# A change to a kernel

A Trainium2 kernel in Tile. Each change is traced through the code before it is run; then its result is given, and at the end why.

## The inputs

The reference program's inputs, by name, type and shape:

~~~text
x: float32 [1250, 768]
src: int32 [20000]
dst: int32 [20000]
edge_weight1: float32 [20000, 1]
L0_gnn_W_ah: float32 [768, 768]
L0_gnn_b_ah: float32 [768]
L0_gnn_W0: float32 [768, 768]
L0_gnn_a_src0: float32 [4, 192]
L0_gnn_a_dst0: float32 [4, 192]
L0_gnn_b0: float32 [768]
L0_gnn_W1: float32 [768, 768]
L0_gnn_a_src1: float32 [4, 192]
L0_gnn_a_dst1: float32 [4, 192]
L0_gnn_b1: float32 [768]
L0_gnn_W2: float32 [768, 768]
L0_gnn_a_src2: float32 [4, 192]
L0_gnn_a_dst2: float32 [4, 192]
L0_gnn_b2: float32 [768]
L0_gnn_W_out: float32 [2304, 768]
L0_gnn_b_out: float32 [768]
L0_mix_W_qkv: float32 [2304, 768]
L0_mix_W_proj: float32 [768, 768]
L0_mix_b_proj: float32 [768]
L0_ffn_Wd: float32 [64, 768]
L0_ffn_Wg: float32 [4, 64]
L0_ffn_We: float32 [4, 64, 64]
L0_ffn_be: float32 [4, 64]
L0_ffn_Wu: float32 [768, 64]
L0_ffn_gamma: float32 [768]
~~~

## The kernel

This version passes the check below. Parts that the changes do not touch are left out, as marked.

~~~python
from contextlib import ExitStack
import concourse.bass as bass
import concourse.tile as tile
from concourse import mybir
from concourse.masks import make_identity
from concourse._compat import with_exitstack
F32 = mybir.dt.float32
F32R = mybir.dt.float32r
F16 = mybir.dt.float16
BF = mybir.dt.bfloat16
I32 = mybir.dt.int32
AF = mybir.ActivationFunctionType
ALU = mybir.AluOpType
AX = mybir.AxisListType
PSUM = bass.MemoryType.PSUM
DRAM = bass.MemoryType.DRAM
N = 1250
D = 768
KC = 6
NT = 10
P = 128
H = 4
C = 192
CP1 = 193
E = 20000
EP = 125
EG = 160
EB = 4
NTAB = 3
TABF = 3060
NEG = -1e30
HSC = 16384.0
GATE = (0, 0)
EDGE0 = 20.0
EDGEB = 10.2
CHT = [(0, 384), (384, 384), (768, 482)]
CH3 = [(0, 418), (418, 416), (834, 416)]
def rows(t):
    return min(P, N - t * P)
def bcast(ap, parts):
    return bass.AP(tensor=ap.tensor, offset=ap.offset, ap=[[0, parts]] + [list(x) for x in ap.ap])
@with_exitstack
def gps_block(ctx, tc, x, src, dst, W_ah, b_ah, W0, as0, ad0, b0, W1, as1, ad1, b1, W2, as2, ad2, b2,
              W_out, b_out, WqkvT, WprojT, b_proj, WdT, WgT, WeT, be, WuT, gamma, out):
    nc = tc.nc
    V, S, G, T = nc.vector, nc.scalar, nc.gpsimd, nc.tensor
    Ws = [W0, W1, W2]
    a_s = [as0, as1, as2]
    a_d = [ad0, ad1, ad2]
    bs = [b0, b1, b2]
    cp = ctx.enter_context(tc.tile_pool(name="cp", bufs=1))
    dr = ctx.enter_context(tc.tile_pool(name="dr", bufs=1, space=DRAM))
    wp = ctx.enter_context(tc.tile_pool(name="wp", bufs=2))
    wr = ctx.enter_context(tc.tile_pool(name="wr", bufs=1))
    tabs = [dr.tile([4, P, TABF], F32, name=f"tab{i}") for i in range(NTAB)]
    keyD = dr.tile([2, EG, EP], F16, name="keyD")
    maskD = dr.tile([NT, P, N], BF, name="maskD")
    LD = dr.tile([N, N], F32, name="LD")
    x1D = dr.tile([D, N], F32, name="x1D")
    accD = dr.tile([N, D + 16], F32, name="accD")[:, 0:D]
    gacD = dr.tile([N, D], F32, name="gacD")
    rowD = dr.tile([24, N], F32, name="rowD")
    uvD = dr.tile([3, 8, N], F32, name="uvD")
    hD = [dr.tile([N, H, 2, CP1], F16, name=f"hD{l}") for l in range(3)]
    ident = cp.tile([P, P], F32, name="ident")
    make_identity(nc, ident)
    identb = cp.tile([P, P], BF, name="identb")
    V.tensor_copy(identb, ident)
    ones = cp.tile([P, P], F32, name="ones")
    V.memset(ones, 1.0)
    epsc = cp.tile([P, 1], F32, name="epsc")
    V.memset(epsc, 1e-5)
    bahc = cp.tile([P, KC], F32, name="bahc")
    bcol = cp.tile([P, 3, KC], F32, name="bcol")
    bout = cp.tile([P, D], F32, name="bout")
    wa = cp.tile([P, KC, 24], F32, name="wa")
    ssq = cp.tile([P, 12], F32, name="ssq")
    V.memset(ssq, 0.0)
    asd = cp.tile([P, NT, 24], F32, name="asd")
    V.memset(asd, 0.0)
    asd8 = cp.tile([P, NT, 24], F32, name="asd8")
    asd2 = cp.tile([P, NT, 24], F32, name="asd2")
    hsc = cp.tile([P, 3], F32, name="hsc")
    hisc = cp.tile([P, 3], F32, name="hisc")
    self_ = cp.tile([6, 3, P], F32, name="self")
    G.memset(self_, 1.0)
    G.affine_select(out=self_, in_=self_, compare_op=ALU.is_ge, fill=0.0, base=0,
                    pattern=[[128, 3], [1, P]], channel_multiplier=-64)
    G.affine_select(out=self_, in_=self_, compare_op=ALU.is_ge, fill=0.0, base=63,
                    pattern=[[-128, 3], [-1, P]], channel_multiplier=64)
    sel = cp.tile([6, 3, P], F32R, name="sel")
    V.tensor_copy(sel, self_)
    class Weights:
        def __init__(self, ap, c):
            self.c = c
            raw = wr.tile([P, 2304], F32, name="wraw", tag="wraw")
            self.raw = raw
            self.r3 = raw.rearrange("p (c o) -> p c o", c=c)
            nc.sync.dma_start(self.r3, ap)
        def split(self, parts=1, pool=False):
            hi = wp.tile([P, 2304], F32R, name="whi", tag="whi")
            lo = wp.tile([P, 2304], F32R, name="wlo", tag="wlo")
            w = 2304 // parts
            for i in range(parts):
                s_ = slice(i * w, (i + 1) * w)
                S.activation(hi[:, s_], self.raw[:, s_], AF.Copy)
                (G if pool else V).tensor_sub(lo[:, s_], self.raw[:, s_], hi[:, s_])
            self.hi = hi.rearrange("p (c o) -> p c o", c=self.c)
            self.lo = lo.rearrange("p (c o) -> p c o", c=self.c)
            return self
    def wview(W, o0, n):
        return W.rearrange("(c p) o -> p c o", p=P)[:, :, o0:o0 + n]
    def mm3(ps, pairs):
        k = len(pairs)
        for i, (ah, al, bh, bl) in enumerate(pairs):
            T.matmul(ps, ah, bh, start=(i == 0), stop=False)
            T.matmul(ps, ah, bl, start=False, stop=False)
            T.matmul(ps, al, bh, start=False, stop=(i == k - 1))
    class Side:
        def __init__(self):
            self.now = 0.0
            self.credit = 0.0
            self.q = []
        def add(self, gen, after=0.0):
            self.q.append((after, gen))
        def tick(self, pe, own=0.0):
            self.now += pe
            self.credit = min(self.credit + pe - own, 6.0)
            while self.credit > 0 and self.q:
                for i, (after, gen) in enumerate(self.q):
                    if after <= self.now:
                        break
                else:
                    break
                try:
                    r = next(gen)
                    if isinstance(r, tuple):
                        self.q[i] = (r[0], gen)
                    else:
                        self.credit -= r
                except StopIteration:
                    self.q.pop(i)
        def finish(self):
            for _, gen in self.q:
                for _ in gen:
                    pass
            self.q = []
    side = Side()
    es = ExitStack()
    ep = es.enter_context(tc.tile_pool(name="ep", bufs=1, side="right"))
    ep2 = es.enter_context(tc.tile_pool(name="ep2", bufs=3, side="right"))
    pp = ExitStack()
    psm = pp.enter_context(tc.tile_pool(name="psm", bufs=3, space=PSUM))
    pss = pp.enter_context(tc.tile_pool(name="pss", bufs=3, space=PSUM))
    pst = pp.enter_context(tc.tile_pool(name="pst", bufs=2, space=PSUM))
    pa = ExitStack()
    io = pa.enter_context(tc.tile_pool(name="io", bufs=2))
    ap1 = pa.enter_context(tc.tile_pool(name="ap1", bufs=1))
    xh = ap1.tile([P, KC, N], F32R, name="xh")
    xl = ap1.tile([P, KC, N], F32R, name="xl")
    kvbd = ap1.tile([P, KC, P], F32, name="kvbd")
    kse = ap1.tile([P, KC, 6], F32, name="kse")
    kvs = ExitStack()
    kv1 = kvs.enter_context(tc.tile_pool(name="kv1", bufs=1))
    ln1 = kvs.enter_context(tc.tile_pool(name="ln1", bufs=1))
    ln2 = kvs.enter_context(tc.tile_pool(name="ln2", bufs=2))
    lnx = kvs.enter_context(tc.tile_pool(name="lnx", bufs=10))
    def mmtile(name="mm"):
        return psm.tile([P, 512], F32, name=name, tag="mm")
    def sptile(name="sp"):
        return pss.tile([P, 512], F32, name=name, tag="sp")
    def trtile():
        return pst.tile([P, 4, P], F32, name="tr", tag="tr")
    def transp3(src_t, n, c0):
        ps = trtile()
        for c in range(3):
            T.transpose(ps[:, c, :n], src_t[:n, (c0 + c) * P:(c0 + c + 1) * P], ident[:n, :n])
        return ps[:, 0:3, :n]
    srci = ep.tile([EP, EG], I32, name="srci")
    dsti = ep.tile([EP, EG], I32, name="dsti")
    nc.scalar.dma_start(srci, src.rearrange("(p g) -> p g", p=EP))
    nc.scalar.dma_start(dsti, dst.rearrange("(p g) -> p g", p=EP))
    srcf = ep.tile([EP, EG], F32, name="srcf")
    dstf = ep.tile([EP, EG], F32, name="dstf")
    V.tensor_copy(srcf, srci)
    V.tensor_copy(dstf, dsti)
    for i, f in enumerate((srcf, dstf)):
        pk = trtile()
        T.transpose(pk[:, 0, :EP], f[:, 0:P], ident[:EP, :EP])
        T.transpose(pk[:EG - P, 1, :EP], f[:, P:EG], ident[:EP, :EP])
        kT = ep.tile([P, 2, EP], F16, name=f"kT{i}")
# ... lines 192 to 196 left out
    def load_x(t):
        n = rows(t)
        xts[t] = lnx.tile([P, D], F32, name="xt", tag="xt")
        nc.sync.dma_start(xts[t][:n], x[t * P:t * P + n, :])
    for t in range(2):
        load_x(t)
    wk0 = Weights(wview(WqkvT, D, 384), KC)
    for t in range(2, NT):
        load_x(t)
    zt = ep.tile([P, TABF // 4], F32, name="zt")
    G.memset(zt, 0.0)
    zt4 = bass.AP(tensor=zt.tensor, offset=zt.offset, ap=[list(zt.ap[0]), [0, 4], list(zt.ap[1])])
    def zero_table(i, t):
        G.tensor_copy(zt[0:1, 0:1], mvs[0:1, t, 0:1])
        G.memset(zt[0:1, 0:1], 0.0)
        for q in range(4):
            nc.sync.dma_start(tabs[i][q].rearrange("p (a f) -> p a f", a=4), zt4)
    mvs = ln1.tile([P, NT, 2], F32, name="mvs")
    V.memset(mvs, 1.0)
    rsd = ln1.tile([P, NT], F32, name="rsd")
    S.activation(rsd[:, 0:1], epsc, AF.Sqrt)
    def ln_stats(t0, t1):
        for t in range(t0, t1):
            n = rows(t)
            st = ln2.tile([P, 2, 6], F32, name="bnst", tag="bnst")
            V.bn_stats(st[:n, 0], xts[t][:n, 0:384])
            V.bn_stats(st[:n, 1], xts[t][:n, 384:768])
            V.bn_aggr(mvs[:n, t], st[:n])
        S.activation(rsd[:, t0:t1], mvs[:, t0:t1, 1], AF.Sqrt, bias=epsc)
        V.reciprocal(rsd[:, t0:t1], rsd[:, t0:t1])
    def ln_apply(t):
        n = rows(t)
        xn = ln2.tile([P, D], F32, name="xn", tag="xn")
        V.tensor_scalar(xn[:n], xts[t][:n], mvs[:n, t, 0:1], rsd[:n, t:t + 1], op0=ALU.subtract, op1=ALU.mult)
        for c0 in (0, 3):
            ps = transp3(xn, n, c0)
            S.activation(xh[:, c0:c0 + 3, t * P:t * P + n], ps, AF.Copy)
            V.tensor_sub(xl[:, c0:c0 + 3, t * P:t * P + n], ps, xh[:, c0:c0 + 3, t * P:t * P + n])
    ln_stats(0, 2)
    ln_apply(0)
    wk0.split(3)
    ln_apply(1)
    ln_stats(2, 5)
    zero_table(0, 4)
    key = ep.tile([EP, EG], F32, name="key")
    V.scalar_tensor_tensor(key, srcf, float(N), dstf, op0=ALU.mult, op1=ALU.add)
    kw = ep.tile([2, EP], F16, name="kw")
    V.memset(kw, 1.0)
    V.memset(kw[0:1], float(N))
    tri = ep.tile([P, P], F32, name="tri")
    G.memset(tri, 1.0)
    G.affine_select(out=tri, in_=tri, compare_op=ALU.is_ge, fill=257.0, base=0,
                    pattern=[[1, P]], channel_multiplier=-1)
    dmi = ep.tile([EP, 1], I32, name="dmi")
    G.iota(dmi, pattern=[[0, 1]], base=N * N, channel_multiplier=1)
    dmy = ep.tile([EP, 1], F32, name="dmy")
    V.tensor_copy(dmy, dmi)
    enc = ep.tile([EP, EG], F32, name="enc")
    idxf = ep.tile([EP, EG], F32, name="idxf")
    idx = ep.tile([EP, EG], I32, name="idx")
    bef = ep.tile([EP, EG], F32, name="bef")
    scr = ep.tile([EP, EP], BF, name="scr")
    tod = ep.tile([EP, EG], F32, name="tod")
    V.tensor_scalar(tod, key, -1.0, dmy, op0=ALU.mult, op1=ALU.add)
    tflat = [t.rearrange("q p (f o) -> (q p f) o", o=1) for t in tabs]
    def edges():
        kr = None
        for b in range(EG // EB):
            if b % 5 == 0:
                kr = ep2.tile([2, 5 * EB, EP], F16, name="kr")
                nc.sync.dma_start(kr, keyD[:, b * EB:(b + 5) * EB, :])
            pk = sptile("pk")
            kb = pk[:EP, :EB * EP].rearrange("p (g e) -> p g e", g=EB)
            T.matmul(kb, kw, kr[:, (b % 5) * EB:(b % 5 + 1) * EB, :], start=True, stop=True)
            for g in range(EB):
                gg = b * EB + g
                V.scalar_tensor_tensor(scr, kb[:, g], key[:, gg:gg + 1], tri[:EP, :EP], op0=ALU.is_equal,
                                       op1=ALU.mult, accum_out=enc[:, gg:gg + 1])
            if b % 2 == 0:
                continue
            sl = slice((b - 1) * EB, (b + 1) * EB)
            V.tensor_scalar(bef[:, sl], enc[:, sl], 256.0, None, op0=ALU.is_ge)
            V.tensor_mul(idxf[:, sl], tod[:, sl], bef[:, sl])
            V.tensor_add(idxf[:, sl], idxf[:, sl], key[:, sl])
            V.tensor_copy(idx[:, sl], idxf[:, sl])
            for gg in range((b - 1) * EB, (b + 1) * EB):
                G.indirect_dma_start(out=tflat[gg % NTAB],
                                     out_offset=bass.IndirectOffsetOnAxis(ap=idx[:, gg:gg + 1], axis=0),
                                     in_=enc[:, gg:gg + 1], in_offset=None, compute_op=ALU.add)
            yield 3.0
    ln_stats(5, NT)
    for i in (1, 2):
# ... lines 289 to 291 left out
    kt = kv1.tile([P, NT, 384], F32, name="kt")
    vtp = [kv1.tile([P, 3, 129], F32, name=f"vt{i}") for i in range(3)]
    for i in range(3):
        G.memset(vtp[i][:, :, 128:129], 1.0)
    side.now = 12.0
    def k_group(t, w):
        n = rows(t)
        sl = slice(t * P, t * P + n)
        pk = mmtile()
        mm3(pk[:n, :384], [(xh[:, c, sl], xl[:, c, sl], w.hi[:, c], w.lo[:, c]) for c in range(KC)])
        S.activation(kt[:n, t], pk[:n, :384], AF.Relu, scale=-1.0)
        S.activation(kt[:n, t], kt[:n, t], AF.Exp, scale=-1.0)
        side.tick(2.9, 0.5)
        V.scalar_tensor_tensor(kt[:n, t], pk[:n, :384], 1.0, kt[:n, t], op0=ALU.add, op1=ALU.max)
    def kv_group(t, vt, kv3):
        n = rows(t)
        for q in range(3):
            T.matmul(kv3[:, q], kt[:n, t, q * P:(q + 1) * P], vt[:n, q], start=(t == 0 and q == 0),
                     stop=(t == NT - 1 and q == 2), skip_group_check=True)
    def v_groups(w, nxt):
        kvp = sptile("kvp")
        kv3 = kvp[:, :387].rearrange("p (a e) -> p a e", a=3)
        vts = {}
        for t in range(NT):
            n = rows(t)
            sl = slice(t * P, t * P + n)
            pv = mmtile()
            mm3(pv[:n, :384], [(xh[:, c, sl], xl[:, c, sl], w.hi[:, c], w.lo[:, c]) for c in range(KC)])
            vts[t] = vtp[t % 3]
            S.activation(vts[t][:n, :, :128], pv[:n, :384].rearrange("p (a e) -> p a e", a=3), AF.Copy)
            if t:
                kv_group(t - 1, vts.pop(t - 1), kv3)
            if t == 3:
                nxt.split()
            side.tick(3.6, 0.1)
        return lambda: kv_group(NT - 1, vts.pop(NT - 1), kv3), kv3
    def kv_done(half, kv3):
        V.tensor_copy(kvbd[0:64, half * 3:half * 3 + 3, 0:64], kv3[0:64, :, 0:64])
        V.tensor_copy(kvbd[64:128, half * 3:half * 3 + 3, 64:128], kv3[64:128, :, 64:128])
        for q in range(3):
            V.tensor_copy(kse[0:64, half * 3 + q, 2 * q:2 * q + 1], kv3[0:64, q, 128:129])
            V.tensor_copy(kse[64:128, half * 3 + q, 2 * q + 1:2 * q + 2], kv3[64:128, q, 128:129])
    side.add(edges())
    for t in range(NT):
        if t == 0:
            wv0 = Weights(wview(WqkvT, 2 * D, 384), KC)
        k_group(t, wk0)
        if t + 2 < NT:
            ln_apply(t + 2)
        if t == 7:
            wv0.split()
    wk1 = Weights(wview(WqkvT, D + 384, 384), KC)
    last_kv, kv3 = v_groups(wv0, wk1)
    wv1 = Weights(wview(WqkvT, 2 * D + 384, 384), KC)
    for t in range(NT):
        k_group(t, wk1)
# ... lines 348 to 360 left out
    x1p = x1s.enter_context(tc.tile_pool(name="x1p", bufs=2))
    x1q = x1s.enter_context(tc.tile_pool(name="x1q", bufs=1))
    xfw = x1s.enter_context(tc.tile_pool(name="xfw", bufs=4))
    ms = ExitStack()
    mp2 = ms.enter_context(tc.tile_pool(name="mp2", bufs=2, side="right"))
    mp4 = ms.enter_context(tc.tile_pool(name="mp4", bufs=4, side="right"))
# ... lines 367 to 371 left out
    gid = cp.tile([P, P], F32, name="gid")
    def tables():
        cnts = {}
        for j in range(NT + 3):
            if j < NT:
                n = rows(j)
                cnt = mp4.tile([P, N], F32, name="cnt", tag="cnt")
# ... lines 379 to 390 left out
            ng = mp2.tile([P, N], BF, name="ng", tag="ng")
# ... lines 392 to 395 left out
            mst = mp2.tile([P, NT, P], BF, name="mst", tag="mst")
            for t0, t1 in ((0, 5), (5, 9), (9, 10)):
                pt = pst.tile([P, 8, P], BF, name="trb", tag="tr")
# ... lines 399 to 408 left out
    def attention_prep():
        yield from tables()
        ms.close()
        for l in range(3):
            yield from maxima(l)
    abs_ = {}
    raws = {}
    for l in range(3):
        for sd, a in enumerate((a_s[l], a_d[l])):
            abs_[l, sd] = x1q.tile([P, D], F32, name=f"ab{l}{sd}")
            nc.sync.dma_start(abs_[l, sd], bcast(a.rearrange("h c -> (h c)"), P))
    def fold_load(c):
        for l in range(3):
            raws[l, c] = xfw.tile([P, D], F32, name="xfw", tag="xfw")
            nc.sync.dma_start(raws[l, c], Ws[l][c * P:(c + 1) * P, :])
    def fold_vectors(c):
        for l in range(3):
            w = raws.pop((l, c))
            for sd in range(2):
                for h in range(H):
                    col = l * 8 + sd * 4 + h
                    asc = xfw.tile([P, C], BF, name="asc", tag="asc")
                    V.tensor_tensor_reduce(asc, w[:, h * C:(h + 1) * C], abs_[l, sd][:, h * C:(h + 1) * C],
                                           op0=ALU.mult, op1=ALU.add, scale=1.0, scalar=0.0,
                                           accum_out=wa[:, c, col:col + 1])
    fold_load(0)
    pr = [sptile(f"pr{i}") for i in range(3)]
    wh1 = Weights(wview(W_ah, 384, 384), KC)
    wq0 = None
    rows_todo = []
    for ct in range(KC):
        w = (wh0, wh1)[ct // 3]
        cc = ct % 3
        x1 = x1p.tile([P, N], F32, name="x1", tag="x1")
        if ct + 1 < KC:
            fold_load(ct + 1)
        fold_vectors(ct)
        for i, (n0, nn) in enumerate(CH3):
            ps = mmtile()
            mm3(ps[:, :nn], [(w.hi[:, c, cc * P:(cc + 1) * P], w.lo[:, c, cc * P:(cc + 1) * P],
                              xh[:, c, n0:n0 + nn], xl[:, c, n0:n0 + nn]) for c in range(KC)])
            S.activation(x1[:, n0:n0 + nn], ps[:, :nn], AF.Relu, bias=bahc[:, ct:ct + 1])
            if rows_todo:
                rows_todo.pop(0)()
            side.tick(3.8)
        def row_product(i, ct=ct, x1=x1):
            n0, nn = CH3[i]
            T.matmul(pr[i][:24, :nn], wa[:, ct], x1[:, n0:n0 + nn], start=(ct == 0), stop=(ct == KC - 1))
        rows_todo += [lambda i=i, f=row_product: f(i) for i in range(3)]
        nc.sync.dma_start(x1D[ct * P:(ct + 1) * P, :], x1)
        sq = x1q.tile([P, N], BF, name="sq", tag="sq")
        S.activation(sq, x1, AF.Square, accum_out=ssq[:, ct:ct + 1])
        if ct == 0:
            wh1.split()
            wq0 = Weights(wview(WqkvT, 0, 384), KC)
        if ct == 4:
            wq0.split()
    for f in rows_todo:
        f()
    rowt = x1q.tile([24, N], F32, name="rowt")
    for i, (n0, nn) in enumerate(CH3):
        V.tensor_copy(rowt[:, n0:n0 + nn], pr[i][:24, :nn])
    nc.sync.dma_start(rowD, rowt)
    def columns():
        for t in range(NT):
            n = rows(t)
            ps = trtile()
            T.transpose(ps[:n, 0, :24], rowt[:, t * P:t * P + n], ident[:24, :24])
            V.tensor_copy(asd[:n, t], ps[:n, 0, :24])
        V.tensor_scalar(asd8, asd, 0.8, None, op0=ALU.mult)
        V.tensor_scalar(asd2, asd, 0.2, None, op0=ALU.mult)
    columns()
    x1s.close()
    mps = {}
    def maxima(l):
        if 1 not in mps:
            side_ms = ExitStack()
            mps[0] = side_ms
            mps[1] = side_ms.enter_context(tc.tile_pool(name="mp1", bufs=1, side="right"))
            mps[2] = side_ms.enter_context(tc.tile_pool(name="mp2b", bufs=2, side="right"))
        mp1, mp2b = mps[1], mps[2]
        asb = mp1.tile([P, H, N], F32, name="asb", tag="asb")
        for h in range(H):
            nc.sync.dma_start(asb[:, h], bcast(rowD[l * 8 + h, :], P))
        mx = mp2b.tile([P, NT, H], F32, name="mx", tag="mx")
        V.memset(mx, 0.0)
        mks = {}
        for t in range(NT + 1):
            if t < NT:
                mks[t] = mp2b.tile([P, N], BF, name="mk", tag="mk")
# ... lines 499 to 504 left out
            for h in range(H):
                sc = mp1.tile([P, N], BF, name="msc", tag="msc")
# ... lines 507 to 511 left out
        V.scalar_tensor_tensor(mx, mx, 0.2, mx, op0=ALU.mult, op1=ALU.max)
        uv = mp2b.tile([P, NT, 8], F32, name="uv", tag="uv")
# ... lines 514 to 516 left out
        for t0 in (0, 4, 8):
# ... lines 518 to 522 left out
            uvr = mp2b.tile([8, 512], F32, name="uvr", tag="uvr")
# ... lines 524 to 527 left out
    q1 = qs.enter_context(tc.tile_pool(name="q1", bufs=1))
    q2 = qs.enter_context(tc.tile_pool(name="q2", bufs=2))
    q5 = qs.enter_context(tc.tile_pool(name="q5", bufs=5))
    bprow = q1.tile([P, D], F32, name="bprow")
    nc.sync.dma_start(bprow, bcast(b_proj, P))
    mq = {}
    def fold_kv(half):
        wpr = wr.tile([P, 2304], F32, name="wraw", tag="wraw")
        w3 = wpr.rearrange("p (c o) -> p c o", c=3)
        nc.sync.dma_start(w3, WprojT.rearrange("(c p) o -> p c o", p=P)[:, half * 3:half * 3 + 3, :])
        yield 0
        mh = wp.tile([P, 2304], F32R, name="whi", tag="whi").rearrange("p (c o) -> p c o", c=3)
        ml = wp.tile([P, 2304], F32R, name="wlo", tag="wlo").rearrange("p (c o) -> p c o", c=3)
        mq[half] = (mh, ml)
        kvTs = []
        for cc in range(3):
            ps = trtile()
            T.transpose(ps[:, 0], kvbd[:, half * 3 + cc], ident)
            kvTs.append(q2.tile([P, P], F32, name="kvT", tag="kvT"))
            V.tensor_copy(kvTs[-1], ps[:, 0])
            yield 0
            for o in range(2):
                osl = slice(o * 384, (o + 1) * 384)
                pm = mmtile()
                T.matmul(pm[:, :384], kvTs[cc], w3[:, cc, osl], start=True, stop=True)
                S.activation(mh[:, cc, osl], pm[:, :384], AF.Copy)
                V.tensor_sub(ml[:, cc, osl], pm[:, :384], mh[:, cc, osl])
                yield 0
    def q_groups(half, ci, wq):
        n0, nn = CHT[ci]
        qts = []
        for cc in range(3):
            ps = mmtile()
            mm3(ps[:, :nn], [(wq.hi[:, c, cc * P:(cc + 1) * P], wq.lo[:, c, cc * P:(cc + 1) * P],
                              xh[:, c, n0:n0 + nn], xl[:, c, n0:n0 + nn]) for c in range(KC)])
            qt = q5.tile([P, 482], F32, name="qt", tag="qt")
            qts.append(qt)
            S.activation(qt[:, :nn], ps[:, :nn], AF.Relu, scale=-1.0)
            S.activation(qt[:, :nn], qt[:, :nn], AF.Exp, scale=-1.0)
            yield nn / 128.0, 0.5
            V.scalar_tensor_tensor(qt[:, :nn], ps[:, :nn], 1.0, qt[:, :nn], op0=ALU.add, op1=ALU.max)
        pd = sptile("pd")
        for cc in range(3):
            T.matmul(pd[:6, :nn], kse[:, half * 3 + cc], qts[cc][:, :nn], start=(cc == 0), stop=(cc == 2))
        dn = q1.tile([6, 482], F32, name="dn", tag="dn")
        dh = q1.tile([6, 482], F32R, name="dh", tag="dh")
        dl = q1.tile([6, 482], F32R, name="dl", tag="dl")
        V.tensor_scalar(dn[:, :nn], pd[:6, :nn], 1e-6, None, op0=ALU.add)
        V.reciprocal(dn[:, :nn], dn[:, :nn])
        S.activation(dh[:, :nn], dn[:, :nn], AF.Copy)
        V.tensor_sub(dl[:, :nn], dn[:, :nn], dh[:, :nn])
        qh = q2.tile([P, 3, 482], F32R, name="qh", tag="qh")
        ql = q2.tile([P, 3, 482], F32R, name="ql", tag="ql")
        yield 2.0, 4.0
        for cc in range(3):
            pb = sptile("pb")
            T.matmul(pb[:, :nn], sel[:, cc], dh[:, :nn], start=True, stop=False)
            T.matmul(pb[:, :nn], sel[:, cc], dl[:, :nn], start=False, stop=True)
            V.tensor_mul(qts[cc][:, :nn], pb[:, :nn], qts[cc][:, :nn])
            S.activation(qh[:, cc, :nn], qts[cc][:, :nn], AF.Copy)
            V.tensor_sub(ql[:, cc, :nn], qts[cc][:, :nn], qh[:, cc, :nn])
        mq[half, ci] = (qh, ql)
        if (half, ci) == GATE:
            V.tensor_copy(gid[0:1, 0:1], ql[0:1, 2, 0:1])
            V.tensor_copy(gid, ident)
            side.add(attention_prep())
        yield 1.2, 3.0
    xadd = {}
    def mix_groups(half, ci):
        n0, nn = CHT[ci]
        qh, ql = mq.pop((half, ci))
        mh, ml = mq[half]
        for t in range(n0 // P, (n0 + nn + P - 1) // P):
            n = rows(t)
            sl = slice(t * P, t * P + n)
            qsl = slice(t * P - n0, t * P - n0 + n)
            st = io.tile([P, D], F32, name="st", tag="st")
            for o in range(2):
                osl = slice(o * 384, (o + 1) * 384)
                po = mmtile()
                mm3(po[:n, :384], [(qh[:, cc, qsl], ql[:, cc, qsl], mh[:, cc, osl], ml[:, cc, osl])
                                   for cc in range(3)])
                yield 1.45, 0.5 if half == 0 else 0.0
                if half == 0:
                    V.tensor_add(st[:n, osl], po[:n, :384], bprow[:n, osl])
                else:
                    S.activation(st[:n, osl], po[:n, :384], AF.Copy)
            if half == 0:
                nc.sync.dma_start(accD[sl, :], st[:n])
                G.dma_start(accD[sl, :], x[sl, :], accum_op=ALU.add)
            else:
                G.dma_start(accD[sl, :], st[:n], accum_op=ALU.add)
    def run(*gens):
        gens = list(gens)
        while gens:
            for g in list(gens):
                try:
                    pe, own = next(g)
                    side.tick(pe, own)
                except StopIteration:
                    gens.remove(g)
    def small(gen):
        for _ in gen:
            yield 0.6, 0.3
    fk0 = fold_kv(0)
    next(fk0)
    run(q_groups(0, 0, wq0))
    run(q_groups(0, 1, wq0), small(fk0))
    wq1 = Weights(wview(WqkvT, 384, 384), KC)
    run(mix_groups(0, 0))
    run(q_groups(0, 2, wq0))
    run(mix_groups(0, 1))
    wq1.split()
    run(q_groups(1, 0, wq1), mix_groups(0, 2))
    fk1 = fold_kv(1)
    next(fk1)
    run(q_groups(1, 1, wq1), small(fk1))
    wf = [Weights(wview(Ws[0], 0, 384), KC)]
    run(mix_groups(1, 0))
    run(q_groups(1, 2, wq1))
    run(mix_groups(1, 1))
    run(mix_groups(1, 2))
    qs.close()
    pa.close()
    fs = ExitStack()
    f1 = fs.enter_context(tc.tile_pool(name="f1", bufs=1))
    f2 = fs.enter_context(tc.tile_pool(name="f2", bufs=2))
    xch = f1.tile([P, KC, N], F32R, name="xch")
    xcl = f1.tile([P, KC, N], F32R, name="xcl")
    for c in range(KC):
        xc = f2.tile([P, N], F32, name="xc", tag="xc")
        nc.sync.dma_start(xc, x1D[c * P:(c + 1) * P, :])
        S.activation(xch[:, c], xc, AF.Copy)
        V.tensor_sub(xcl[:, c], xc, xch[:, c])
    def norm(w, l, half):
        sq = f1.tile([P, 2304], BF, name="wsq", tag="wsq")
        S.activation(sq, w.raw, AF.Square, accum_out=ssq[:, 6 + 2 * l + half:7 + 2 * l + half])
    def scale(l):
        pb = trtile()
        T.matmul(pb[:, 0, :12], ones, ssq, start=True, stop=True)
        nb = f2.tile([P, 4], F32, name="nb", tag="nb")
        V.reduce_sum(nb[:, 0:1], pb[:, 0, 0:6], axis=AX.X)
        V.reduce_sum(nb[:, 1:2], pb[:, 0, 6 + 2 * l:8 + 2 * l], axis=AX.X)
        V.tensor_scalar(nb[:, 0:2], nb[:, 0:2], 1e-30, None, op0=ALU.max)
        S.activation(nb[:, 0:2], nb[:, 0:2], AF.Sqrt)
        V.scalar_tensor_tensor(hisc[:, l:l + 1], nb[:, 0:1], 1.0 / HSC, nb[:, 1:2], op0=ALU.mult, op1=ALU.mult)
        V.reciprocal(hsc[:, l:l + 1], hisc[:, l:l + 1])
    def feat_groups(l, half, w):
        hds = hD[l].rearrange("n (g h) a c -> n g h a c", g=2)
        for t in range(NT):
            n = rows(t)
            sl = slice(t * P, t * P + n)
            ps = mmtile()
            mm3(ps[:n, :384], [(xch[:, c, sl], xcl[:, c, sl], w.hi[:, c], w.lo[:, c]) for c in range(KC)])
            yield 2.9, 0.7
            if half == 0 and t == 0:
                scale(l)
            ht = f2.tile([P, 2, 2, CP1], F16, name="ht", tag="ht")
            G.memset(ht[:, :, 0, C:CP1], 1.0)
            G.memset(ht[:, :, 1, C:CP1], 0.0)
            p3 = ps[:n, :384].rearrange("p (h c) -> p h c", h=2)
            S.activation(ht[:n, :, 0, :C], p3, AF.Copy, scale=hsc[:n, l:l + 1])
            V.scalar_tensor_tensor(ht[:n, :, 1, :C], p3, hsc[:n, l:l + 1],
                                   ht[:n, :, 0, :C], op0=ALU.mult, op1=ALU.subtract)
            nc.sync.dma_start(hds[sl, half], ht[:n])
    norm(wf[0], 0, 0)
    wf[0].split()
    wf.append(Weights(wview(Ws[0], 384, 384), KC))
    norm(wf[1], 0, 1)
    wf[1].split()
    for l in range(3):
        for half in range(2):
            i = 2 * l + half
            if i + 2 < 6:
                l2, h2 = divmod(i + 2, 2)
                wf.append(Weights(wview(Ws[l2], h2 * 384, 384), KC))
            run(feat_groups(l, half, wf[i]))
            if i + 2 < 6:
                norm(wf[i + 2], l2, h2)
                wf[i + 2].split()
    side.finish()
    fs.close()
    if 0 in mps:
        mps[0].close()
    pp.close()
    ho2 = ctx.enter_context(tc.tile_pool(name="ho2", bufs=2))
    bs_ = ExitStack()
    hp2 = bs_.enter_context(tc.tile_pool(name="hp2", bufs=2))
    hp4 = bs_.enter_context(tc.tile_pool(name="hp4", bufs=4))
    psm = bs_.enter_context(tc.tile_pool(name="psmB", bufs=2, space=PSUM))
    pst = bs_.enter_context(tc.tile_pool(name="pstB", bufs=1, space=PSUM))
    agp = bs_.enter_context(tc.tile_pool(name="agp", bufs=5, space=PSUM))
    NH = 12
    NG = NH * NT
    hss, ubs, vbs, wts, phs, pls, ags, outs = {}, {}, {}, {}, {}, {}, {}, {}
    def load_head(hd):
        l, h = divmod(hd, H)
        hs = hp2.tile([P, NT, 2, CP1], F16, name="hs", tag="hs")
        nc.sync.dma_start(hs[:, 0:9], hD[l][0:9 * P, h].rearrange("(t p) a c -> p t a c", p=P))
        nc.sync.dma_start(hs[:98, 9], hD[l][9 * P:N, h])
        hss[hd] = hs
        ubs[hd] = hp2.tile([P, N], F32, name="ub", tag="ub")
        vbs[hd] = hp2.tile([P, N], F32, name="vb", tag="vb")
        nc.sync.dma_start(ubs[hd], bcast(uvD[l, h, :], P))
        nc.sync.dma_start(vbs[hd], bcast(uvD[l, 4 + h, :], P))
    def col(hd):
        l, h = divmod(hd, H)
        return l * 8 + h
    def st_w(g):
        if g >= NG:
            return
        hd, j = divmod(g, NT)
        n = rows(j)
        c = col(hd)
        wts[g] = hp4.tile([P, N], F32, name="wt", tag="wt")
        V.scalar_tensor_tensor(wts[g][:n], ubs[hd][:n], asd8[:n, j, c:c + 1], vbs[hd][:n], op0=ALU.add, op1=ALU.max)
        G.dma_start(wts[g][:n], LD[j * P:j * P + n, :], accum_op=ALU.add)
    pfs = {}
    def st_p(g):
        if g >= NG:
            return
        hd, j = divmod(g, NT)
        n = rows(j)
        c = col(hd)
        wt = wts.pop(g)
        pf = hp2.tile([P, N], F32, name="pf", tag="pf")
        phs[g] = hp2.tile([P, N], F16, name="ph", tag="ph")
        S.activation(pf[:n], wt[:n], AF.Exp, bias=asd2[:n, j, c:c + 1])
        S.activation(phs[g][:n], wt[:n], AF.Exp, bias=asd2[:n, j, c:c + 1])
        pfs[g] = pf
    def st_l(g):
        if g >= NG:
            return
        hd, j = divmod(g, NT)
        n = rows(j)
        pls[g] = hp2.tile([P, N], F16, name="pl", tag="pl")
        V.tensor_sub(pls[g][:n], pfs.pop(g)[:n], phs[g][:n])
    def st_a(g):
        hd, j = divmod(g, NT)
        n = rows(j)
        if j == 0:
            ags[hd] = [agp.tile([P, 2, 256], F32, name="ag", tag="ag") for _ in range(5)]
        ph, pl, hs = phs.pop(g), pls.pop(g), hss[hd]
        for t in range(NT):
            m = rows(t)
            o = ags[hd][t // 2][:m, t % 2]
            dsl = slice(t * P, t * P + m)
            T.matmul(o[:, :CP1], ph[:n, dsl], hs[:n, j, 0], start=(j == 0 and t % 2 == 0), stop=False,
                     skip_group_check=True)
            T.matmul(o[:, :C], ph[:n, dsl], hs[:n, j, 1, :C], start=False, stop=False, skip_group_check=True)
            T.matmul(o[:, :CP1], pl[:n, dsl], hs[:n, j, 0], start=False, stop=(j == NT - 1),
                     skip_group_check=True)
    def evac(hd):
# ... lines 781 to 783 left out
        if h % 2 == 0:
            outs[hd // 2] = ho2.tile([P, NT, 2 * C], F32, name="outp", tag="outp")
        outp = outs[hd // 2]
        rs = hp2.tile([P, NT], F32, name="rs", tag="rs")
# ... lines 788 to 796 left out
        for t in range(NT):
# ... lines 798 to 801 left out
            else:
                V.tensor_scalar(o, ag[t // 2][:m, t % 2, :C], rs[:m, t:t + 1], None, op0=ALU.mult)
    def wo_view(pi):
        return W_out.rearrange("(c p) o -> p c o", p=P)[:, pi * 3:pi * 3 + 3, :]
    wos = {}
    nts = {}
    def node_tile(pi, t, pst_, pool):
        n = rows(t)
        l, q = divmod(pi, 2)
        ps = pst_.tile([P, 4, P], F32, name="tr", tag="tr")
        for c in range(3):
            T.transpose(ps[:, c, :n], outs[pi][:n, t, c * P:(c + 1) * P], ident[:n, :n])
        nf = pool.tile([P, 3, P], F32, name="nf", tag="nf")
        nh = pool.tile([P, 3, P], F32R, name="nh", tag="nh")
        nl = pool.tile([P, 3, P], F32R, name="nl", tag="nl")
# ... lines 817 to 821 left out
    def out_product(pi, t, o, psm_):
        n = rows(t)
        nh, nl = nts[pi, t]
        w = wos[pi]
        osl = slice(o * 384, (o + 1) * 384)
        po = psm_.tile([P, 512], F32, name="mm", tag="mm")
        mm3(po[:n, :384], [(nh[:, c, :n], nl[:, c, :n], w.hi[:, c, osl], w.lo[:, c, osl]) for c in range(3)])
        return po
    def project(pi):
        sts = {}
        node_tile(pi, 0, pst, ho2)
        yield
        for t in range(NT):
            n = rows(t)
            sl = slice(t * P, t * P + n)
            st = hp2.tile([P, D], F32, name="st", tag="st")
            for o in range(2):
                osl = slice(o * 384, (o + 1) * 384)
                po = out_product(pi, t, o, psm)
                if o == 0 and t + 1 < NT:
                    node_tile(pi, t + 1, pst, ho2)
                yield
                if pi == 0:
                    V.tensor_add(st[:n, osl], po[:n, :384], bout[:n, osl])
                else:
                    S.activation(st[:n, osl], po[:n, :384], AF.Copy)
            nts.pop((pi, t))
            if pi == 0:
                nc.sync.dma_start(gacD[sl, :], st[:n])
            else:
                G.dma_start(gacD[sl, :], st[:n], accum_op=ALU.add)
        outs.pop(pi)
    fill = iter(())
    load_head(0)
    for g in range(3):
        st_w(g)
    st_p(0)
    st_l(0)
    for g in range(NG):
        hd, j = divmod(g, NT)
        pi = hd // 2
        if j == 0 and hd:
            evac(hd - 1)
        if j == 2 and hd + 1 < NH:
            load_head(hd + 1)
        if hd % 2 == 0 and j == 0 and pi:
            fill = project(pi - 1)
        st_w(g + 3)
        st_p(g + 1)
        if j == 0 and hd:
            next(fill, None)
        if j == 0 and hd and hd % 2 == 0:
            next(fill, None)
        st_a(g)
        next(fill, None)
        st_l(g + 1)
        if hd % 2 == 0 and j == 4:
            wos[pi] = Weights(wo_view(pi), 3)
        if hd % 2 == 1 and j == 6:
            wos[pi].split()
    for _ in fill:
        pass
    evac(NH - 1)
    bs_.close()
    tp1 = ctx.enter_context(tc.tile_pool(name="tp1", bufs=1))
    tp2 = ctx.enter_context(tc.tile_pool(name="tp2", bufs=2))
    gb = tp1.tile([64, D], F32, name="gb")
    nc.sync.dma_start(gb, bcast(gamma, 64))
    wu = tp1.tile([64, D], F32, name="wu")
    nc.sync.dma_start(wu, WuT)
    V.tensor_mul(wu, wu, gb)
    wd = tp1.tile([P, KC, 64], F32, name="wd")
    nc.sync.dma_start(wd, WdT.rearrange("(c p) r -> p c r", p=P))
    wx = tp1.tile([65, 324], F32, name="wx")
# ... lines 896 to 900 left out
    prio = tp1.tile([P, 4], F32, name="prio")
    for e in range(4):
        V.memset(prio[:, e:e + 1], float(4 - e))
    tokm = tp1.tile([P, 1], F32, name="tokm")
    V.memset(tokm, 1.0)
    V.memset(tokm[0:5], 0.0)
    tp5 = ctx.enter_context(tc.tile_pool(name="tp5", bufs=6))
    psm = ctx.enter_context(tc.tile_pool(name="psmT", bufs=4, space=PSUM))
    pst = ctx.enter_context(tc.tile_pool(name="pstT", bufs=4, space=PSUM))
    gts, xrs, ys, pos, mvt, yns, yTs, tTs, fls = {}, {}, {}, {}, {}, {}, {}, {}, {}
    def trT():
        return pst.tile([P, 4, P], F32, name="tr", tag="tr")
    def mmT():
        return psm.tile([P, 512], F32, name="mm", tag="mm")
    def t_load(t):
        if t >= NT:
            return
        n = rows(t)
        gts[t] = tp2.tile([P, D], F32, name="gt", tag="gt")
        nc.sync.dma_start(gts[t][:n], gacD[t * P:t * P + n, :])
        xrs[t] = tp2.tile([P, D], F32, name="xr", tag="xr")
        nc.sync.dma_start(xrs[t][:n], accD[t * P:t * P + n, :])
    def t_sum(t):
        n = rows(t)
        y = tp5.tile([P, D], F32, name="y", tag="y")
# ... lines 926 to 931 left out
        st = tp2.tile([P, 2, 6], F32, name="bnst", tag="bnst")
        V.bn_stats(st[:n, 0], y[:n, 0:384])
        V.bn_stats(st[:n, 1], y[:n, 384:768])
        mvt[t] = tp2.tile([P, 2], F32, name="bnmv", tag="bnmv")
        V.bn_aggr(mvt[t][:n], st[:n])
    def t_norm(t):
        n = rows(t)
        mv = mvt.pop(t)
        rs = tp2.tile([P, 1], F32, name="bnrs", tag="bnrs")
        S.activation(rs[:n], mv[:n, 1:2], AF.Sqrt, bias=epsc[:n])
        V.reciprocal(rs[:n], rs[:n])
        yns[t] = tp2.tile([P, D], F32, name="yn", tag="yn")
        V.tensor_scalar(yns[t][:n], ys[t][:n], mv[:n, 0:1], rs[:n], op0=ALU.subtract, op1=ALU.mult)
    def t_transpose(t):
        n = rows(t)
        yn = yns.pop(t)
        yT = tp2.tile([P, KC, P], F32, name="yT", tag="yT")
        for c0 in (0, 3):
            ps = trT()
            for c in range(3):
                T.transpose(ps[:, c, :n], yn[:n, (c0 + c) * P:(c0 + c + 1) * P], ident[:n, :n])
            S.activation(yT[:, c0:c0 + 3, :n], ps[:, 0:3, :n], AF.Copy)
        yTs[t] = yT
    def t_down(t):
        n = rows(t)
        yT = yTs.pop(t)
        pg = mmT()
        for c in range(KC):
            T.matmul(pg[:64, :n], wd[:, c], yT[:, c, :n], start=(c == 0), stop=(c == KC - 1))
        tT = tp2.tile([65, P], F32, name="tT", tag="tT")
        G.memset(tT[64:65], 1.0)
        S.activation(tT[:64, :n], pg[:64, :n], AF.Gelu)
        tTs[t] = tT
    def t_experts(t):
# ... lines 966 to 969 left out
        mxl = tp2.tile([P, 1], F32, name="mxl", tag="mxl")
        V.reduce_max(mxl[:n], lg, axis=AX.X)
        nm = tp2.tile([P, 1], F32, name="nm", tag="nm")
        V.tensor_scalar(nm[:n], mxl[:n], -1.0, None, op0=ALU.mult)
        ex = tp2.tile([P, 4], F32, name="ex", tag="ex")
        se = tp2.tile([P, 1], F32, name="se", tag="se")
        S.activation(ex[:n], lg, AF.Exp, bias=nm[:n], accum_out=se[:n])
        oh = tp2.tile([P, 4], F32, name="oh", tag="oh")
        V.scalar_tensor_tensor(oh[:n], lg, mxl[:n], prio[:n], op0=ALU.is_equal, op1=ALU.mult)
        mp_ = tp2.tile([P, 1], F32, name="mpr", tag="mpr")
        V.reduce_max(mp_[:n], oh[:n], axis=AX.X)
        fl = tp2.tile([P, 64], F32, name="fl", tag="fl")
# ... lines 982 to 990 left out
    def t_full(t):
        n = rows(t)
        p2 = trT()
        T.transpose(p2[:64, 0, :n], fls.pop(t)[:n], ident[:n, :n])
        fT = tp2.tile([64, P], F32, name="fT", tag="fT")
        V.tensor_copy(fT[:, :n], p2[:64, 0, :n])
        fls[t] = fT
    def t_up(t):
        n = rows(t)
        fT = fls.pop(t)
        y = ys.pop(t)
        ot = tp2.tile([P, D], F32, name="ot", tag="ot")
        for o in range(2):
            osl = slice(o * 384, (o + 1) * 384)
            po = mmT()
            T.matmul(po[:n, :384], fT[:, :n], wu[:, osl], start=True, stop=True)
            V.tensor_add(ot[:n, osl], po[:n, :384], y[:n, osl])
        nc.sync.dma_start(out[t * P:t * P + n, :], ot[:n])
# ... lines 1009 to 1032 left out
_INS = ['x', 'src', 'dst', 'L0_gnn_W_ah', 'L0_gnn_b_ah', 'L0_gnn_W0', 'L0_gnn_a_src0', 'L0_gnn_a_dst0', 'L0_gnn_b0',
# ... lines 1034 to 1036 left out
_OUTS = [((1250, 768), 'float32')]
def _layout(inputs):
    import numpy as np
    i = {k: np.asarray(v) for k, v in inputs.items()}
    i['WqkvT'] = i['L0_mix_W_qkv'].T
    i['WprojT'] = i['L0_mix_W_proj'].T
    i['WdT'] = i['L0_ffn_Wd'].T
    i['WgT'] = i['L0_ffn_Wg'].T
    i['WeT'] = i['L0_ffn_We'].transpose(2, 0, 1).reshape(64, 256)
    i['be'] = i['L0_ffn_be'].reshape(256)
    i['WuT'] = i['L0_ffn_Wu'].T
    return {k: np.ascontiguousarray(i[k]) for k in _INS}
def kernel(**inputs):
# ... lines 1050 to 1057 left out
    for name in _INS:
        a = laid[name]
        arrays[f"in_{name}_dram"] = a
        args.append(nc.dram_tensor(f"in_{name}_dram", a.shape, _mybir.dt.from_np(a.dtype), kind="ExternalInput").ap())
    for i, (shape, dtype) in enumerate(_OUTS):
        dt = _mybir.dt.from_np(_np.dtype(dtype))
        args.append(nc.dram_tensor(f"out_{i}_dram", shape, dt, kind="ExternalOutput").ap())
# ... lines 1065 to 1069 left out
~~~

## The check

Each version is built for the chip and then run in the instruction-level simulator with its race detector on. The run must end, and the outputs must be finite and agree with the reference within bounds. A version can fail by a data race, a semaphore race, a deadlock, NaN or inf, wrong values, a read of memory that it has not written, or a refusal by the build. The simulator fills memory that was never written with NaN and refuses most reads of bytes that still belong to an earlier tile. Tile gives a tile its slot at its first write; tiles of one tag take their slots in the order in which the code first writes them, while other ready work may be reordered; a deadlock over slots is found when the kernel is built. The race detector takes semaphore waits and drains, with what follows from them, as order. Queue order serves between TensorE's matmuls and transposes, except in the row-tile case below; on another engine it does not order a compute instruction's write after an earlier compute instruction's read, whatever the distance. It also counts as data races, when nothing orders them, two engines on one PSUM bank and 32-partition quadrant, reads included; two matmuls from different row tiles of one tiling mode into one bank and quadrant; and two Pool instructions in which different Q7 cores both read or both write the same 16 partitions, the cores being counted from each operand's start partition. A wait on an engine's compute instruction covers its earlier compute instructions. Most reads of SBUF or PSUM bytes last written under another tensor's name are refused, padding included.

## Change 1, to the kernel above

~~~diff
--- before.py
+++ after.py
@@ -30,11 +30,10 @@
 TABF = 3060
 NEG = -1e30
 HSC = 16384.0
-GATE = (0, 0)
+GATE = (0, 2)
 EDGE0 = 20.0
 EDGEB = 10.2
 CHT = [(0, 384), (384, 384), (768, 482)]
-CH3 = [(0, 418), (418, 416), (834, 416)]
 def rows(t):
     return min(P, N - t * P)
 def bcast(ap, parts):
@@ -156,8 +155,16 @@
     pa = ExitStack()
     io = pa.enter_context(tc.tile_pool(name="io", bufs=2))
     ap1 = pa.enter_context(tc.tile_pool(name="ap1", bufs=1))
-    xh = ap1.tile([P, KC, N], F32R, name="xh")
-    xl = ap1.tile([P, KC, N], F32R, name="xl")
+    xhs, xls = [None] * 3, [None] * 3
+    def new_x(r):
+        xhs[r] = ap1.tile([P, KC, CHT[r][1]], F32R, name=f"xh{r}", tag=f"xh{r}")
+        xls[r] = ap1.tile([P, KC, CHT[r][1]], F32R, name=f"xl{r}", tag=f"xl{r}")
+    def x_tile(t):
+        r = min(t // 3, 2)
+        sl = slice(t * P - CHT[r][0], t * P - CHT[r][0] + rows(t))
+        return xhs[r][:, :, sl], xls[r][:, :, sl]
+    for r in range(3):
+        new_x(r)
     kvbd = ap1.tile([P, KC, P], F32, name="kvbd")
     kse = ap1.tile([P, KC, 6], F32, name="kse")
     kvs = ExitStack()
@@ -228,10 +235,11 @@
         n = rows(t)
         xn = ln2.tile([P, D], F32, name="xn", tag="xn")
         V.tensor_scalar(xn[:n], xts[t][:n], mvs[:n, t, 0:1], rsd[:n, t:t + 1], op0=ALU.subtract, op1=ALU.mult)
+        xh, xl = x_tile(t)
         for c0 in (0, 3):
             ps = transp3(xn, n, c0)
-            S.activation(xh[:, c0:c0 + 3, t * P:t * P + n], ps, AF.Copy)
-            V.tensor_sub(xl[:, c0:c0 + 3, t * P:t * P + n], ps, xh[:, c0:c0 + 3, t * P:t * P + n])
+            S.activation(xh[:, c0:c0 + 3], ps, AF.Copy)
+            V.tensor_sub(xl[:, c0:c0 + 3], ps, xh[:, c0:c0 + 3])
     ln_stats(0, 2)
     ln_apply(0)
     wk0.split(3)
@@ -296,9 +304,9 @@
     side.now = 12.0
     def k_group(t, w):
         n = rows(t)
-        sl = slice(t * P, t * P + n)
+        xh, xl = x_tile(t)
         pk = mmtile()
-        mm3(pk[:n, :384], [(xh[:, c, sl], xl[:, c, sl], w.hi[:, c], w.lo[:, c]) for c in range(KC)])
+        mm3(pk[:n, :384], [(xh[:, c], xl[:, c], w.hi[:, c], w.lo[:, c]) for c in range(KC)])
         S.activation(kt[:n, t], pk[:n, :384], AF.Relu, scale=-1.0)
         S.activation(kt[:n, t], kt[:n, t], AF.Exp, scale=-1.0)
         side.tick(2.9, 0.5)
@@ -314,9 +322,9 @@
         vts = {}
         for t in range(NT):
             n = rows(t)
-            sl = slice(t * P, t * P + n)
+            xh, xl = x_tile(t)
             pv = mmtile()
-            mm3(pv[:n, :384], [(xh[:, c, sl], xl[:, c, sl], w.hi[:, c], w.lo[:, c]) for c in range(KC)])
+            mm3(pv[:n, :384], [(xh[:, c], xl[:, c], w.hi[:, c], w.lo[:, c]) for c in range(KC)])
             vts[t] = vtp[t % 3]
             S.activation(vts[t][:n, :, :128], pv[:n, :384].rearrange("p (a e) -> p a e", a=3), AF.Copy)
             if t:
@@ -443,16 +451,16 @@
         if ct + 1 < KC:
             fold_load(ct + 1)
         fold_vectors(ct)
-        for i, (n0, nn) in enumerate(CH3):
+        for i, (n0, nn) in enumerate(CHT):
             ps = mmtile()
             mm3(ps[:, :nn], [(w.hi[:, c, cc * P:(cc + 1) * P], w.lo[:, c, cc * P:(cc + 1) * P],
-                              xh[:, c, n0:n0 + nn], xl[:, c, n0:n0 + nn]) for c in range(KC)])
+                              xhs[i][:, c], xls[i][:, c]) for c in range(KC)])
             S.activation(x1[:, n0:n0 + nn], ps[:, :nn], AF.Relu, bias=bahc[:, ct:ct + 1])
             if rows_todo:
                 rows_todo.pop(0)()
             side.tick(3.8)
         def row_product(i, ct=ct, x1=x1):
-            n0, nn = CH3[i]
+            n0, nn = CHT[i]
             T.matmul(pr[i][:24, :nn], wa[:, ct], x1[:, n0:n0 + nn], start=(ct == 0), stop=(ct == KC - 1))
         rows_todo += [lambda i=i, f=row_product: f(i) for i in range(3)]
         nc.sync.dma_start(x1D[ct * P:(ct + 1) * P, :], x1)
@@ -466,7 +474,7 @@
     for f in rows_todo:
         f()
     rowt = x1q.tile([24, N], F32, name="rowt")
-    for i, (n0, nn) in enumerate(CH3):
+    for i, (n0, nn) in enumerate(CHT):
         V.tensor_copy(rowt[:, n0:n0 + nn], pr[i][:24, :nn])
     nc.sync.dma_start(rowD, rowt)
     def columns():
@@ -559,7 +567,7 @@
         for cc in range(3):
             ps = mmtile()
             mm3(ps[:, :nn], [(wq.hi[:, c, cc * P:(cc + 1) * P], wq.lo[:, c, cc * P:(cc + 1) * P],
-                              xh[:, c, n0:n0 + nn], xl[:, c, n0:n0 + nn]) for c in range(KC)])
+                              xhs[ci][:, c], xls[ci][:, c]) for c in range(KC)])
             qt = q5.tile([P, 482], F32, name="qt", tag="qt")
             qts.append(qt)
             S.activation(qt[:, :nn], ps[:, :nn], AF.Relu, scale=-1.0)
@@ -617,6 +625,14 @@
                 G.dma_start(accD[sl, :], x[sl, :], accum_op=ALU.add)
             else:
                 G.dma_start(accD[sl, :], st[:n], accum_op=ALU.add)
+    def load_x1(r):
+        n0, w = CHT[r]
+        new_x(r)
+        for c in range(KC):
+            xc = q2.tile([P, 482], F32, name="xc", tag="xc")
+            nc.sync.dma_start(xc[:, :w], x1D[c * P:(c + 1) * P, n0:n0 + w])
+            S.activation(xhs[r][:, c], xc[:, :w], AF.Copy)
+            V.tensor_sub(xls[r][:, c], xc[:, :w], xhs[r][:, c])
     def run(*gens):
         gens = list(gens)
         while gens:
@@ -639,74 +655,66 @@
     run(mix_groups(0, 1))
     wq1.split()
     run(q_groups(1, 0, wq1), mix_groups(0, 2))
+    load_x1(0)
     fk1 = fold_kv(1)
     next(fk1)
     run(q_groups(1, 1, wq1), small(fk1))
+    load_x1(1)
     wf = [Weights(wview(Ws[0], 0, 384), KC)]
     run(mix_groups(1, 0))
     run(q_groups(1, 2, wq1))
+    load_x1(2)
     run(mix_groups(1, 1))
     run(mix_groups(1, 2))
     qs.close()
-    pa.close()
     fs = ExitStack()
     f1 = fs.enter_context(tc.tile_pool(name="f1", bufs=1))
     f2 = fs.enter_context(tc.tile_pool(name="f2", bufs=2))
-    xch = f1.tile([P, KC, N], F32R, name="xch")
-    xcl = f1.tile([P, KC, N], F32R, name="xcl")
-    for c in range(KC):
-        xc = f2.tile([P, N], F32, name="xc", tag="xc")
-        nc.sync.dma_start(xc, x1D[c * P:(c + 1) * P, :])
-        S.activation(xch[:, c], xc, AF.Copy)
-        V.tensor_sub(xcl[:, c], xc, xch[:, c])
     def norm(w, l, half):
         sq = f1.tile([P, 2304], BF, name="wsq", tag="wsq")
         S.activation(sq, w.raw, AF.Square, accum_out=ssq[:, 6 + 2 * l + half:7 + 2 * l + half])
     def scale(l):
         pb = trtile()
         T.matmul(pb[:, 0, :12], ones, ssq, start=True, stop=True)
-        nb = f2.tile([P, 4], F32, name="nb", tag="nb")
+        nb = cp.tile([P, 4], F32, name="nb", tag="nb")
         V.reduce_sum(nb[:, 0:1], pb[:, 0, 0:6], axis=AX.X)
         V.reduce_sum(nb[:, 1:2], pb[:, 0, 6 + 2 * l:8 + 2 * l], axis=AX.X)
         V.tensor_scalar(nb[:, 0:2], nb[:, 0:2], 1e-30, None, op0=ALU.max)
         S.activation(nb[:, 0:2], nb[:, 0:2], AF.Sqrt)
         V.scalar_tensor_tensor(hisc[:, l:l + 1], nb[:, 0:1], 1.0 / HSC, nb[:, 1:2], op0=ALU.mult, op1=ALU.mult)
         V.reciprocal(hsc[:, l:l + 1], hisc[:, l:l + 1])
+    def feature(l, half, t, w, xt_, pool):
+        n = rows(t)
+        ps = mmtile()
+        mm3(ps[:n, :384], [(xt_[0][:, c], xt_[1][:, c], w.hi[:, c], w.lo[:, c]) for c in range(KC)])
+        yield 2.9, 0.7
+        if half == 0 and t == 0:
+            scale(l)
+        ht = pool.tile([P, 2, 2, CP1], F16, name="ht", tag="ht")
+        G.memset(ht[:, :, 0, C:CP1], 1.0)
+        G.memset(ht[:, :, 1, C:CP1], 0.0)
+        p3 = ps[:n, :384].rearrange("p (h c) -> p h c", h=2)
+        S.activation(ht[:n, :, 0, :C], p3, AF.Copy, scale=hsc[:n, l:l + 1])
+        V.scalar_tensor_tensor(ht[:n, :, 1, :C], p3, hsc[:n, l:l + 1],
+                               ht[:n, :, 0, :C], op0=ALU.mult, op1=ALU.subtract)
+        nc.sync.dma_start(hD[l].rearrange("n (g h) a c -> n g h a c", g=2)[t * P:t * P + n, half], ht[:n])
     def feat_groups(l, half, w):
-        hds = hD[l].rearrange("n (g h) a c -> n g h a c", g=2)
         for t in range(NT):
-            n = rows(t)
-            sl = slice(t * P, t * P + n)
-            ps = mmtile()
-            mm3(ps[:n, :384], [(xch[:, c, sl], xcl[:, c, sl], w.hi[:, c], w.lo[:, c]) for c in range(KC)])
-            yield 2.9, 0.7
-            if half == 0 and t == 0:
-                scale(l)
-            ht = f2.tile([P, 2, 2, CP1], F16, name="ht", tag="ht")
-            G.memset(ht[:, :, 0, C:CP1], 1.0)
-            G.memset(ht[:, :, 1, C:CP1], 0.0)
-            p3 = ps[:n, :384].rearrange("p (h c) -> p h c", h=2)
-            S.activation(ht[:n, :, 0, :C], p3, AF.Copy, scale=hsc[:n, l:l + 1])
-            V.scalar_tensor_tensor(ht[:n, :, 1, :C], p3, hsc[:n, l:l + 1],
-                                   ht[:n, :, 0, :C], op0=ALU.mult, op1=ALU.subtract)
-            nc.sync.dma_start(hds[sl, half], ht[:n])
+            yield from feature(l, half, t, w, x_tile(t), f2)
     norm(wf[0], 0, 0)
     wf[0].split()
     wf.append(Weights(wview(Ws[0], 384, 384), KC))
     norm(wf[1], 0, 1)
     wf[1].split()
-    for l in range(3):
-        for half in range(2):
-            i = 2 * l + half
-            if i + 2 < 6:
-                l2, h2 = divmod(i + 2, 2)
-                wf.append(Weights(wview(Ws[l2], h2 * 384, 384), KC))
-            run(feat_groups(l, half, wf[i]))
-            if i + 2 < 6:
-                norm(wf[i + 2], l2, h2)
-                wf[i + 2].split()
+    for i in range(4):
+        l2, h2 = divmod(i + 2, 2)
+        wf.append(Weights(wview(Ws[l2], h2 * 384, 384), KC))
+        run(feat_groups(i // 2, i % 2, wf[i]))
+        norm(wf[i + 2], l2, h2)
+        wf[i + 2].split()
     side.finish()
     fs.close()
+    pa.close()
     if 0 in mps:
         mps[0].close()
     pp.close()
@@ -851,7 +859,18 @@
             else:
                 G.dma_start(gacD[sl, :], st[:n], accum_op=ALU.add)
         outs.pop(pi)
-    fill = iter(())
+    def features2():
+        for t in range(NT):
+            n = rows(t)
+            xq = ho2.tile([P, KC, P], F32, name="xq", tag="xq")
+            nc.sync.dma_start(xq[:, :, :n], x1D.rearrange("(c p) n -> p c n", p=P)[:, :, t * P:t * P + n])
+            xqh = ho2.tile([P, KC, P], F32R, name="xqh", tag="xqh")
+            xql = ho2.tile([P, KC, P], F32R, name="xql", tag="xql")
+            S.activation(xqh[:, :, :n], xq[:, :, :n], AF.Copy)
+            V.tensor_sub(xql[:, :, :n], xq[:, :, :n], xqh[:, :, :n])
+            for half in range(2):
+                yield from feature(2, half, t, wf[4 + half], (xqh[:, :, :n], xql[:, :, :n]), hp2)
+    fill = features2()
     load_head(0)
     for g in range(3):
         st_w(g)
@@ -875,6 +894,9 @@
         st_a(g)
         next(fill, None)
         st_l(g + 1)
+        if pi == 0 and hd == 1 and j == 9:
+            for _ in fill:
+                pass
         if hd % 2 == 0 and j == 4:
             wos[pi] = Weights(wo_view(pi), 3)
         if hd % 2 == 1 and j == 6:
~~~

### Trace

1. Hunks in order.
 - `GATE` becomes (0, 2) and `CH3` goes.
 - `xh`/`xl` become three range tiles each in `ap1`, tags `xh0..2`/`xl0..2`, read through `x_tile` or as whole ranges.
 - `ln_apply`, `k_group`, `v_groups`, the x1 loop and `q_groups` follow the new tiles; `pr` and `rowt` use `CHT`.
 - `load_x1` adds `xc` in `q2` and refills the range tags.
 - `pa.close()` moves after `fs.close()`, `xch`/`xcl` go, and `nb` moves to `cp`.
 - `feature` is factored out, and the feature loop covers layers 0 and 1.
 - `features2` computes layer 2 inside attention as `fill`, with `xq`, `xqh`, `xql` in `ho2`, `ht` in `hp2`, and a drain at hd=1, j=9.

2. Indices of `x_tile`. t=0: r=0, columns 0..128. t=3: r=1, 384-384=0. t=6: r=2, 0. t=9: min(3,2)=2, 1152-768=384 to 482, which is the width of range 2. `xh[:, c0:c0 + 3]` is [128,3,n] and matches `ps[:, 0:3, :n]`, also for n=98. The ten tiles fill all 1250 columns before the x1 loop reads whole ranges.

3. CHT in the x1 loop. Chunks 384, 384 and 482 sum to 1250; 482 fp32 is 1928 bytes, inside the 2 KiB bank that the Trainium skill's PSUM page allows one matmul. `row_product` and the `rowt` copy use the same list, so `pr[i]` is written and read over equal widths.

4. Refill of the ranges: can `load_x1` overwrite values still needed? `load_x1(0)` follows `run(q_groups(1, 0, wq1), ...)`, the last reader of the old `xhs[0]`. `load_x1(1)` follows q_groups(1,1) and `load_x1(2)` follows q_groups(1,2). The mix groups read `qh`/`ql`, not `xhs`/`xls`. Each new tile's first write waits for its predecessor's accessors, all earlier in the code. Six channels write the whole width, so every byte read by `feat_groups` is written under the new tile. `x1D` was written in full by `nc.sync.dma_start(x1D[ct * P:(ct + 1) * P, :], x1)`, and Tile orders that read.

5. Gate. q_groups(0,2) runs once, with `ql` just written; `gid` is written by two Vector copies and `attention_prep` is queued after them. Its work starts later, and `side.finish()` still drains it before `load_head` reads `LD` and `uvD`. The body of `tables` is partly left out; the printed lines do not tie it to an earlier gate.

6. Pool order. `pa` lies under `qs` and then under `fs` on the left; `fs` closes first, so the order is nested. The right-hand pools are separate.

7. Space in the LN phase, with 32-byte rounding: `cp` 11712 with `nb`, `wp` 36864, `wr` 9216, `io` 6144, `ap1` 63232, `kv1` 20064, `ln1`/`ln2` 6432, `lnx` 30720, sum 184384. The printed tiles of `ep` and `ep2` give about 26656, total 211040 against about 208 KiB. The change adds only `nb` there: 9216+9216+11584 equals 30016, the old rounded size of one x tile.

8. Space in the q phase: left base 127168, and the `qs` pools with `xc` are 3072+5856+1024+23168+3904+9760 = 46784, against 49856 for the x1 pools that coexisted with the same `ms` pools. `mp1`/`mp2b`, opened later, show about 32.6 KB where 39040 bytes remain. Fits.

9. Space in attention: 57792 base, `ho2` 39936 before, 18432 new, `hp2` 67120 before, `ht` 3136, `hp4` 20096: about 206.5 KB? That sum needs checking: `hs` 15488, `ub`/`vb`/`pf` 30144, `ph`/`pl` 10112, `rs` 128 and `st` 6144 give 62016, not 67120. The total is then 201408, leaving 11584 bytes. The bodies of `evac` and `node_tile` are partly left out, but their printed tiles are counted.

10. PSUM in attention. `mmtile` and `trtile` close over `psm` and `pst`, which are rebound to `psmB` and `pstB` before `features2` runs. Banks stay 2+1+5=8. `scale(2)` takes the one `tr` slot before any `node_tile` needs it.

11. Operands of `features2`. The DMA gives [128,6,n]; ScalarE makes `xqh`, VectorE subtracts two SBUF operands that both start at partition 0. GpSimd touches only `ht` in SBUF. `norm` for i+2=4,5 fills `ssq` columns 10 and 11 in the loop at i=2,3, and `fs` is still open. `hsc` column 2 is written at t=0, half 0, before its first use in the same `feature` call.

12. Weight slots. `whi` order ends wf[4], wf[5], wos[0] with two slots, so `wos[0].split()` needs wf[4]'s slot. Calls of `next(fill)`: ten in g=0..9, two at g=10, one each for g=11..16, so 18 when the split is emitted at hd=1, j=6. There are 20 units; unit 19 (t=9, half 0) reads wf[4] and is emitted at g=17, after the split. Is this a cycle?

13. The split's ScalarE write waits for unit 19's matmuls. Unit 19 needs `xqh`/`xql` for t=9, whose slots need units 15 and 16; it needs the `mm` slot of unit 17, freed by its ScalarE and VectorE reads; those need the `ht` slot of unit 15, freed by its store. None of these reads `wos[0].hi` or `.lo`, and none takes a later turn in `whi` or `wlo`. `wos[1]`'s load into `wraw` waits for the split, but nothing in unit 19 waits for that load. The t=9 ScalarE work comes after the split in code, yet it is other ready work and may go ahead. So the dependency graph closes without a cycle; the cost is a stall. It relies on that reordering, which is the main exposure.

14. The end of the fill. Calls 19 and 20 come at g=17 and 18; the call at g=19 ends the generator, and the drain finds nothing. `fill = project(0)` is set at g=20. `hD[2]` is first read by `load_head(8)` at hd=7, long after. `project(0)` uses wos[0] after the split.

15. Weighing. Shapes, values, refills and space all close. The riskiest new access is unit 19's read of wf[4] across `wos[0].split()`, closed by the absence of any path from unit 19 back to that split. A slot deadlock at build is the leading alternative. The forecast is a pass.

Verdict before the run: it passes the check (chance of passing: 69 in 100).

### Result

The version passed the check.

## Why change 1 passed

A near version read memory that it had not written, or went out of bounds:

~~~text
RuntimeError: Attempt to read data for sbuf tensor xh1_3933 (id: 371) accessed memory that's potentially conflicting with
  - xh1_131 (line 160, id: 23)
~~~

From that version to this one:

~~~diff
--- before.py
+++ after.py
@@ -156,13 +156,14 @@
     io = pa.enter_context(tc.tile_pool(name="io", bufs=2))
     ap1 = pa.enter_context(tc.tile_pool(name="ap1", bufs=1))
-    xhs, xls = [], []
-    def new_x():
-        xhs[:] = [ap1.tile([P, KC, w], F32R, name=f"xh{r}", tag=f"xh{r}") for r, (_, w) in enumerate(CHT)]
-        xls[:] = [ap1.tile([P, KC, w], F32R, name=f"xl{r}", tag=f"xl{r}") for r, (_, w) in enumerate(CHT)]
+    xhs, xls = [None] * 3, [None] * 3
+    def new_x(r):
+        xhs[r] = ap1.tile([P, KC, CHT[r][1]], F32R, name=f"xh{r}", tag=f"xh{r}")
+        xls[r] = ap1.tile([P, KC, CHT[r][1]], F32R, name=f"xl{r}", tag=f"xl{r}")
     def x_tile(t):
         r = min(t // 3, 2)
         sl = slice(t * P - CHT[r][0], t * P - CHT[r][0] + rows(t))
         return xhs[r][:, :, sl], xls[r][:, :, sl]
-    new_x()
+    for r in range(3):
+        new_x(r)
     kvbd = ap1.tile([P, KC, P], F32, name="kvbd")
     kse = ap1.tile([P, KC, 6], F32, name="kse")
@@ -627,4 +628,5 @@
     def load_x1(r):
         n0, w = CHT[r]
+        new_x(r)
         for c in range(KC):
             xc = q2.tile([P, 482], F32, name="xc", tag="xc")
@@ -654,5 +656,4 @@
     wq1.split()
     run(q_groups(1, 0, wq1), mix_groups(0, 2))
-    new_x()
     load_x1(0)
     fk1 = fold_kv(1)
~~~

The easiest place to break is the reuse of the x ranges while the second half of the q products is still running. After `run(q_groups(1, 0, wq1), mix_groups(0, 2))`, range 0 has no reader left, but `q_groups(1, 1, wq1)` and `q_groups(1, 2, wq1)` still read `xhs[1]` and `xhs[2]`. The line that keeps this right is `new_x(r)` inside `load_x1(r)`: it rebinds one range, and each call follows that range's last q group.

The near version called `new_x()` for all three ranges before `load_x1(0)`. `q_groups(1, 1, wq1)` then read the new `xh1` tile through `xhs[ci]`, although only `load_x1(1)`, later in the code, writes it. The message fits that: data read for `xh1_3933` lay in memory conflicting with `xh1_131`, the first tile of that tag. Its read is likely the matmul of `q_groups(1, 1, wq1)`, as the message does not name the instruction.

The deciding rule comes from the check's text and the message: most reads of SBUF or PSUM bytes last written under another tensor's name are refused. Tile does not repair a Python name rebound too early. The kernel before the change kept one `xh` for all q groups and loaded x1 into separate `xch`/`xcl`.

On a chip. No chip run of this version is shown, and a pass in the simulator leaves that open.

The trace in hindsight. Step 4 decided it: it names each range's last reader before its refill.

Step 7's "`ap1` 63232" is false: 60032 + 3072 + 160 = 63264, so "sum 184384" should be 184416 and "total 211040" should be 211072. Step 8 carries this on: "left base 127168" is 127200 and "39040 bytes remain" is about 38,800. Both phases still fit by these sums.

Step 9 corrects its own 67120 to 62016; 201408 is right, and 11584 should be about 11,400. The counts of steps 12 and 14 hold.

Step 5's "before `load_head` reads `LD` and `uvD`" is false for `LD`: `load_head` reads `hD` and `uvD`, and `st_w` reads `LD`. Both come after `side.finish()`, so the step's conclusion stands.

Steps 5, 7, 8 and 9 lean on partly left-out code, and the space totals of steps 7 to 9 cover printed tiles only. The pass settles that the build found room and that the wait of `wos[0].split()` on unit 19 makes no slot deadlock.

To carry over. When a change recreates tiles behind shared Python names in order to reuse their slots, list the last reader of each tile and check that each name is rebound only after it, range by range.
